# A change to a kernel

A Trainium2 kernel in raw Bass. Each change is traced through the code before it is run; then its result is given, and at the end why.

## The inputs

The reference program's inputs, by name, type and shape:

~~~text
L0_attn_x: float32 [4, 1024, 256]
L0_attn_Wq_down: float32 [256, 1024]
L0_attn_Wk_down: float32 [256, 1024]
L0_attn_Wv_down: float32 [256, 1024]
L0_attn_Wq_up_c: float32 [64, 8]
L0_attn_Wq_up_e: float32 [64, 8]
L0_attn_Wk_up_c: float32 [64, 8]
L0_attn_Wk_up_e: float32 [64, 8]
L0_attn_Wv_up: float32 [64, 16]
L0_attn_Wc: float32 [256, 256]
L0_ffn_gate_weight: float32 [8, 256]
L0_ffn_gate_up_proj: float32 [8, 512, 256]
L0_ffn_down_proj: float32 [8, 256, 256]
L0_ffn_similarity_matrix: float32 [8, 8]
~~~

## The kernel

This version passes the check below. Parts that the changes do not touch are left out, as marked.

~~~python
from contextlib import ExitStack
import numpy as np
import concourse.bass as bass
import concourse.mybir as mybir
F32 = mybir.dt.float32
F32R = mybir.dt.float32r
BF16 = mybir.dt.bfloat16
I32 = mybir.dt.int32
U32 = mybir.dt.uint32
ALU = mybir.AluOpType
ACT = mybir.ActivationFunctionType
AX = mybir.AxisListType
P = 128
# ... lines 14 to 16 left out
class Shapes:
    def __init__(self, x, gate_up, H=16):
        self.B, self.T, self.C = x.shape
        self.N = self.B * self.T
        self.NT = self.N // P
        self.E, f2, _ = gate_up.shape
# ... lines 23 to 28 left out
        self.H = H
        self.DH = self.C // H
# ... lines 31 to 33 left out
        self.engine, self.sem, self.n = engine, sem, 0
# ... lines 35 to 38 left out
class Route:
    def __init__(self, nc, sh, name, ctx, sem, FROM, weight, slot_u, block_expert, begin, started, oh_lo, consts):
        NT, E, NB = sh.NT, sh.E, sh.NB
        sb = lambda n, s, d=F32: ctx.enter_context(nc.sbuf_tensor(f"{name}_{n}", s, d))
        ps = lambda n, s: ctx.enter_context(nc.psum_tensor(f"{name}_{n}", s, F32))
        self.sh, self.FROM, self.weight, self.slot_u, self.block_expert = sh, FROM, weight, slot_u, block_expert
        self.consts, self.NQ, self.CH = consts, len(FROM) - 1, 2 * NT // 8
        self.G = G = max(b - a for a, b in zip(FROM, FROM[1:]))
# ... lines 47 to 50 left out
        self.count, self.carry = sb("count", [P, NT, E], BF16), sb("carry", [P, self.NQ + 1, G, E], BF16)
        self.eq, self.cand, self.rest = (sb(n, [P, G, E]) for n in ("eq", "cand", "rest"))
        self.least, self.top = sb("least", [P, G]), [sb(f"top{k}", [P, NT]) for k in range(2)]
        self.some, self.firsts = sb("some", [P, E]), sb("firsts", [P, E])
        self.mine = sb("mine", [P, G, 2, E])
# ... lines 56 to 71 left out
        assert G * E <= self.TOT and self.ONE + NT // 2 * E <= 512
# ... lines 73 to 87 left out
    def ranks(self, pe, q):
        E, NQ, count, carry, H = self.sh.E, self.NQ, self.count, self.carry, self.sh.NT // 2
        ones_b, upper_b = self.consts["ones_b"], self.consts["upper_b"]
# ... lines 91 to 99 left out
        if q == NQ - 1:
            pe.matmul(self.psR[q][:, self.TOT:self.TOT + E], ones_b[:, :], carry[:, NQ, 0, :], start=True, stop=True)
            for i in range(2):
                m = pe.matmul(self.psR[q][:, self.ONE:self.ONE + H * E], ones_b[:, :], self.oh[:, H * i:H * i + H, 0, :],
# ... lines 104 to 117 left out
    def partitions(self, act, i):
        act.wait_ge(self.hi_made, i + 1)
        tp = self.oh_tp[i % 3]
        act.activation(tp[:, :, 1, :], tp[:, :, 0, :], ACT.Copy, scale=self.consts["p_idx"][:, 0:1]).then_inc(self.p_made, 1)
    def prepare(self, dve, T):
        E, iota_e = self.sh.E, self.consts["iota_e"]
# ... lines 124 to 126 left out
    def choose(self, dve, T, q, k, source):
# ... lines 128 to 130 left out
        T(dve.tensor_reduce(self.top[k][:, at], source, AX.X, ALU.max))
        T(dve.tensor_tensor(self.eq[:, 0:n, :], source, over_e(self.top[k][:, at]), ALU.is_equal))
        T(dve.scalar_tensor_tensor(self.cand[:, 0:n, :], self.eq[:, 0:n, :], -float(E), over_t(self.consts["iota_e8"][:, :]),
                                   ALU.mult, ALU.add))
        T(dve.tensor_reduce(self.least[:, 0:n], self.cand[:, 0:n, :], AX.X, ALU.min))
        T(dve.tensor_tensor(self.oh[:, at, k, :], over_t(self.consts["iota_e"][:, :]), over_e(self.least[:, 0:n]), ALU.is_equal))
    def choices(self, dve, T, q, lg):
# ... lines 138 to 143 left out
        T(dve.tensor_reduce(self.some[:, :], c.rearrange("p t e -> p e t"), AX.X, ALU.add))
        T(dve.tensor_tensor(self.carry[:, q + 1, :, :], self.carry[:, q, :, :],
                            self.some[:, :].unsqueeze(1).to_broadcast([P, self.G, E]), ALU.add))
        dve.engine_nop().then_inc(self.counted, 1)
    def place(self, dve, T, q):
# ... lines 149 to 152 left out
        T(dve.tensor_reduce(self.rank[:, at, :], self.mine[:, 0:n, :, :], AX.X, ALU.add))
# ... lines 154 to 158 left out
    def low_places(self, dve, q):
        sh = self.sh
        for t in range(self.FROM[q], self.FROM[q + 1]):
            for k in range(2):
                m = dve.tensor_scalar(self.low(2 * t + k), self.consts["iota_fb"][:, :], self.lo[:, t, k:k + 1],
                                      float(sh.Y0 // P + t + sh.NT * k), ALU.is_equal, ALU.mult)
        m.then_inc(self.lo_made, 1)
    def block_places(self, dve, i):
        NB = self.sh.NB
# ... lines 168 to 170 left out
        dve.tensor_tensor(self.oh_tp[i % 3][:, :, 0, :], self.consts["iota_b"][:, :].unsqueeze(1).to_broadcast([P, 8, NB]),
# ... lines 172 to 175 left out
    def begins(self, dve, T):
# ... lines 177 to 183 left out
        T(dve.tensor_reduce(self.starts[:, :], self.eqs[:, :, :], AX.X, ALU.add))
    def shift(self, dve, T):
        NT, E = self.sh.NT, self.sh.E
        T(dve.tensor_tensor(self.begin.rearrange("p t k e -> p (t k) e"), self.oh[:, :, :, :].rearrange("p t k e -> p (t k) e"),
                            self.starts[:, :].unsqueeze(1).to_broadcast([P, 2 * NT, E]), ALU.mult))
        T(dve.tensor_reduce(self.begun[:, :, :], self.begin, AX.X, ALU.add))
        T(dve.tensor_tensor(self.hi[:, :, :], self.hi[:, :, :], self.begun[:, :, :], ALU.add))
    def similar(self, dve, T):
        E, H = self.sh.E, self.sh.NT // 2
# ... lines 193 to 195 left out
        T(dve.tensor_reduce(self.firsts[:, :], self.psR[self.NQ - 1][:, self.ONE:self.ONE + H * E].rearrange("p (t e) -> p e t", e=E),
                            AX.X, ALU.add))
# ... lines 198 to 201 left out
        T(dve.tensor_reduce(self.best[:, :], self.simm[:, :, :], AX.X, ALU.max))
        T(dve.tensor_tensor(self.eqs[:, :, :], self.simm[:, :, :], by_e(self.best[:, :]), ALU.is_equal))
        T(dve.scalar_tensor_tensor(self.moved[:, :, :], self.eqs[:, :, :], -float(E), by_j(self.consts["iota_e8"][:, :]),
                                   ALU.mult, ALU.add))
    def slots(self, dve, T):
# ... lines 207 to 211 left out
        T(dve.scalar_tensor_tensor(e[:, :], a, 0.0, self.consts["slot_id"][:, :], ALU.is_equal, ALU.mult))
# ... lines 213 to 218 left out
    def experts(self, dve, T):
        E, NB, iota_e, goal, use = self.sh.E, self.sh.NB, self.consts["iota_e"], self.goal, self.use
        T(dve.tensor_reduce(self.best_j[:, :], self.moved[:, :, :], AX.X, ALU.min))
# ... lines 222 to 226 left out
        T(dve.tensor_tensor(goal[:, :], goal[:, :], iota_e[:, :], ALU.add))
        dve.tensor_copy(self.step[:, 0:1], goal[:, 0:1])
        T(dve.tensor_tensor(self.step[:, 1:], goal[:, 1:], goal[:, 0:E - 1], ALU.subtract))
        T(dve.tensor_tensor(self.started, self.consts["iota_b"][:, :].unsqueeze(2).to_broadcast([P, NB, E]),
                            self.starts[:, :].unsqueeze(1).to_broadcast([P, NB, E]), ALU.is_ge))
        T(dve.tensor_tensor(self.started, self.started, self.step[:, :].unsqueeze(1).to_broadcast([P, NB, E]), ALU.mult))
        T(dve.tensor_reduce(self.be_f[:, :], self.started, AX.X, ALU.add))
        T(dve.tensor_copy(self.block_expert[:, :], self.be_f[:, :]))
    def weights(self, dve, T):
        w = self.weight
        dve.wait_ge(self.odds_done, 1)
        T(dve.tensor_scalar(self.weigh[:, :], self.odds[:, :], 1.0, None, ALU.add))
        T(dve.reciprocal(self.weigh[:, :], self.weigh[:, :]))
# ... lines 240 to 246 stand in the diff
    LAST = 2 * sh.B - 1
    BY_POOL = NG - 1
    with ExitStack() as ctx:
        sb = lambda n, s, d=F32: ctx.enter_context(nc.sbuf_tensor(f"{name}_{n}", s, d))
        room = [0]
        def part(width):
            room[0] += width
            return lent.whole[:, room[0] - width:room[0]]
        raw, wide = part(T), part(T)
        at = room[0]
        part(4 * CC * HALF)
        y_hi, y_lo = ([lent.place(f"{name}_{n}{j}", [CC, HALF], at + (2 * i + j) * CC * HALF, F32R) for j in range(2)]
                      for i, n in enumerate(("y_hi", "y_lo")))
        own = Area(nc, ctx, f"{name}_own", NT * P // 2)
        oh_lo = [own.place(f"{name}_oh_lo0", [NT * P], 0, BF16), lent.place(f"{name}_oh_lo1", [NT * P], at, BF16)]
# ... lines 262 to 267 left out
        psW = ctx.enter_context(nc.psum_tensor(f"{name}_psW", [P, W, 512], F32))
        psQ = ctx.enter_context(nc.psum_tensor(f"{name}_psQ", [P, 512], F32))
        route = Route(nc, sh, name, ctx, sem, (0, NT // 2, NT), weight, slot_u, block_expert, raw[:, 0:2 * NT * E], wide[:, 0:NB * E],
                      [a[:, :] for a in oh_lo], consts)
# ... lines 272 to 278 left out
        cols = lambda g: slice((g % 2) * HALF, (g % 2 + 1) * HALF)
        rows = lambda g: Y[g // 4][:, g // 2 % 2, :, cols(g)]
        first = H * (LAST // 2) + H // 2 * (LAST % 2)
        heads_of = slice(first, first + H // 2)
        GU, DN = 2 * sh.F * CC * E, C * CC * E
        with nc.Block(f"{name}_gate") as block:
            @block.sync
            def _(sp):
                def gate_up(i):
                    k, at = i // 8, slice(i % 8 * GU // 8, (i % 8 + 1) * GU // 8)
                    sp.dma_start(wgu[k][:, at].bitcast(F32), wg_d[k, :, at]).then_inc(gu_in, 16)
                def down(k, i):
                    at = slice(i * DN // 4, (i + 1) * DN // 4)
                    sp.dma_start(wdn[k][:, at].bitcast(F32), wd_d[k, :, at]).then_inc(dn_in, 16)
# ... lines 293 to 308 stand in the diff
                for i in range(4):
                    down(0, i)
                for h in range(4):
                    store(h)
                sp.wait_ge(yhi_done, NG)
                sp.wait_ge(dlo_done, NG - BY_POOL)
                for i in range(4):
                    down(1, i)
                for h in range(4, NG):
                    store(h)
                for j in range(RX):
                    sp.wait_ge(xn_out[j], 16 * len(range(j, NG, RX)))
                sp.wait_ge(wg_in, 16 * 4)
                sp.wait_ge(gu_in, 16 * 12)
# ... lines 323 to 343 left out
            def _(act):
# ... lines 345 to 350 left out
                def deviate(i):
                    at = slice(NT // 2 * i, NT // 2 * (i + 1))
                    act.wait_ge(squared, NT // 2 * (i + 1))
                    act.activation(std[:, at], squares[:, at], ACT.Sqrt, bias=consts["eps"][:, 0:1], scale=1.0 / C
                                   ).then_inc(std_done, 1)
                def square(g):
                    act.wait_ge(x_done, 2 * g + 2)
                    act.wait_ge(lg_done, 2 * g + 2)
                    for t in range(W * g, W * g + W):
                        if t >= 2:
                            act.wait_ge(squared, t - 1)
                        act.activation(psQ[:, t % 2 * C:t % 2 * C + C], X[:, t, :], ACT.Square, bias=lg[:, t, E:E + 1],
                                       accum_out=squares[:, t:t + 1]).then_inc(squared, 1)
                def normal(h):
# ... lines 365 to 367 left out
                    for a in range(W):
                        t = W * h + a
                        act.activation(XN[h % RX][:, a, :], X[:, t, :], ACT.Identity, bias=shift[:, t:t + 1],
# ... lines 371 to 394 left out
            def _(pool):
# ... lines 396 to 400 left out
                def scaled(q, z):
                    at = slice(q * HALF + z * HALF // 2, q * HALF + (z + 1) * HALF // 2)
                    y = Y[LAST // 4][:, LAST // 2 % 2, LAST % 2, q * HALF:(q + 1) * HALF]
# ... lines 404 to 418 left out
                for b, rows_b in enumerate(xg):
                    pool.indirect_dma_start(rows_b[:, :], None, xn_d[:, :],
                                            bass.IndirectOffsetOnAxis(ap=slot_u[:, b, 0:1], axis=0)).then_inc(gathered[b], 16)
            @block.vector
            def _(dve):
# ... lines 424 to 428 left out
                def add(g):
                    for u in range(2):
# ... lines 431 to 433 left out
                        dve.tensor_tensor(X[:, at, :], psW[:, 2 * u:2 * u + 2, 0:C], X[:, at, :], ALU.add).then_inc(x_done, 1)
# ... lines 435 to 472 left out
def first_gate(nc, sh, name, sem, X, weight, middle, x_d, xt_d, gate_d, sim_d, gu_d, dn_d, xn_d, wgu, wdn, slot_u, block_expert,
               spare, consts, xg, gathered):
    NT, E, C, F, CC, NB = sh.NT, sh.E, sh.C, sh.F, sh.CC, sh.NB
# ... lines 476 to 479 left out
    with ExitStack() as ctx:
        sb = lambda n, s, d=F32: ctx.enter_context(nc.sbuf_tensor(f"{name}_{n}", s, d))
        ps = lambda n, s: ctx.enter_context(nc.psum_tensor(f"{name}_{n}", s, F32))
        room = [0]
        def part(width):
            room[0] += width
            return spare[:, room[0] - width:room[0]]
# ... lines 487 to 498 left out
        route = Route(nc, sh, name, ctx, sem, (0, NT // 2, NT), weight, slot_u, block_expert,
                      lg_flat[:, 0:2 * NT * E], lg_flat[:, 0:NB * E], [xt_flat.bitcast(BF16)[:, i * NT * P:(i + 1) * NT * P] for i in range(2)], consts)
# ... lines 501 to 511 left out
        def parts(e):
            half = ng // 2
            for i in range(2):
                at = slice(e * ng + i * half, e * ng + (i + 1) * half)
                yield [w[:, at] for w in wgu]
# ... lines 517 to 523 left out
        with nc.Block(f"{name}_gate") as block:
            @block.sync
            def _(sp):
                def weights(e):
                    sp.dma_start(wgu[1][:, e * ng:(e + 1) * ng].bitcast(F32).rearrange("p (c f) -> p c f", c=CC),
# ... lines 529 to 531 left out
                def load(h):
                    at = slice(W * h, W * h + W)
                    sp.dma_start(X[:, at, :], x_t[:, at, :]).then_inc(x_in[h], 16)
# ... lines 535 to 538 left out
                def store(h):
                    src, made, landed, _, n = row(h)
                    sp.wait_ge(made, n)
# ... lines 542 to 566 left out
            def _(pe):
                def score(h):
# ... lines 569 to 571 left out
                    for c in range(CC):
                        m = pe.matmul(psL[h % 2][0:E, :], middle[:, c, 0:E], xT[h % RT][:, c, :], start=c == 0, stop=c == CC - 1)
                    m.then_inc(scored, 1)
                def back(h):
                    q = route.batch_of(W * h)
                    pe.wait_ge(lgt_done, h + 1)
                    for t in range(W):
                        at = (W * h + t - route.FROM[q]) * E
                        m = pe.transpose(logits[q][:, at:at + E], lgT[h % 2][:, t * P:(t + 1) * P],
                                         consts["ident"][0:E, 0:E])
                    m.then_inc(lg_done, 1)
                pe.wait_ge(gate_in, 16)
                for c in range(CC):
                    m = pe.matmul(psM[:, 0:E], consts["ones"][:, :], gate_w[:, c, :], start=c == 0, stop=c == CC - 1)
# ... lines 586 to 597 left out
            def _(act):
                def deviate(i):
                    at = slice(NT // 2 * i, NT // 2 * (i + 1))
                    act.wait_ge(var_done, NT // 2 * (i + 1))
                    act.activation(std[:, at], mv[:, at, 1], ACT.Sqrt, bias=consts["eps"][:, 0:1]).then_inc(std_done, 1)
                def normal(h):
                    dst, made, landed, before, _ = row(h)
# ... lines 605 to 607 left out
                    for a in range(W):
                        t = W * h + a
                        act.activation(dst[:, a, :], X[:, t, :], ACT.Identity, bias=shift[:, t:t + 1],
                                       scale=rstd[:, t:t + 1]).then_inc(made, 1)
# ... lines 612 to 645 left out
            def _(pool):
# ... lines 647 to 656 left out
                for b, rows in enumerate(xg):
                    pool.indirect_dma_start(rows[:, :], None, xn_d[:, :],
                                            bass.IndirectOffsetOnAxis(ap=slot_u[:, b, 0:1], axis=0)).then_inc(gathered[b], 16)
            @block.vector
            def _(dve):
                T = Seq(dve, route.dvs).then
                def measure(h):
                    dve.wait_ge(x_in[h], 16)
                    for t in range(W * h, W * h + W):
                        dve.bn_stats(stats[:, t, :], X[:, t, :]).then_inc(stat_done, 1)
# ... lines 667 to 677 left out
                def normal(h):
                    dst, made, landed, before, _ = row(h)
                    if before:
                        dve.wait_ge(landed, 16 * before)
                    for a in range(W):
                        t = W * h + a
                        dve.tensor_scalar(dst[:, a, :], X[:, t, :], rstd[:, t:t + 1], shift[:, t:t + 1], ALU.mult, ALU.add
                                          ).then_inc(made, 1)
# ... lines 686 to 689 left out
                dve.memset(middle[:, :, E:sh.M], -1.0 / C)
                dve.wait_ge(summed, 1)
                dve.wait_ge(gate_in, 16)
                dve.scalar_tensor_tensor(middle[:, :, 0:E], psM[:, 0:E].unsqueeze(1).to_broadcast([P, CC, E]), -1.0 / C,
# ... lines 694 to 719 left out
def moe(nc, sh, name, gate, X, weight, out_d, xn_d, ys_d, wgu, wdn, consts, out_done, early, w_d):
    NT, E, C, F, CC, NB = sh.NT, sh.E, sh.C, sh.F, sh.CC, sh.NB
    ctx = ExitStack()
    with ctx:
        sb = lambda n, s, d=F32: ctx.enter_context(nc.sbuf_tensor(f"{name}_{n}", s, d))
        held = []
        def sem(n):
            held.append(nc.alloc_semaphore(f"{name}_{n}"))
            return held[-1]
        slot_u = sb("slot_u", [P, NB, 2], U32)
        block_expert = sb("block_expert", [P, NB], I32)
        R = 4
        xg = [sb(f"xg{j}", [P, C]) for j in range(R)]
# ... lines 733 to 735 left out
        gathered, stored = ([sem(f"{n}{j}") for j in range(R)] for n in ("gathered", "stored"))
        saved = sem("saved") if early is not None else None
        gate(sem, slot_u, block_expert, xg, gathered)
        with ExitStack() as c1:
            sb1 = lambda n, s, d=F32: c1.enter_context(nc.sbuf_tensor(f"{name}_{n}", s, d))
            ps1 = lambda n, s, d=F32: c1.enter_context(nc.psum_tensor(f"{name}_{n}", s, d))
            sem1 = lambda n: c1.enter_context(nc.semaphore(f"{name}_{n}"))
# ... lines 743 to 750 left out
            with nc.Block(f"{name}_experts") as block:
                if early is not None:
                    @block.sync
                    def _(sp):
                        early.load(sp, h_done)
                        n = 0
                        for src, dst, width in ((wgu, w_d[0], CC * 2 * F), (wdn, w_d[1], 2 * CC * C)):
# ... lines 758 to 765 left out
                def _(pool):
                    def gather(b):
                        pool.wait_ge(x_turned, b - R + 1)
                        pool.indirect_dma_start(xg[b % R][:, :], None, xn_d[:, :],
                                                bass.IndirectOffsetOnAxis(ap=slot_u[:, b, 0:1], axis=0)
                                                ).then_inc(gathered[b % R], 16)
                    def scatter(b):
                        pool.wait_ge(y_copied, b + 1)
                        pool.indirect_dma_start(ys_d[:, :], bass.IndirectOffsetOnAxis(ap=slot_u[:, b, 1:2], axis=0),
# ... lines 775 to 783 left out
                def _(pe):
# ... lines 785 to 793 left out
                    def turn_x(b):
                        pe.wait_ge(gathered[b % R], 16 * (b // R + 1))
                        for c in range(CC):
                            m = pe.transpose(psX[b % 2][:, c, :], xg[b % R][:, c * P:(c + 1) * P], consts["ident"][:, :])
                        m.then_inc(x_turned, 1)
                    def gate_and_up(b):
                        if b not in expert:
                            expert[b] = pe.value_load(block_expert[0:1, b:b + 1], min_val=0, max_val=E - 1)
# ... lines 802 to 804 left out
                        three(psG[b % 2][:, :], x_hi[b % 2], x_lo[b % 2], wgu, expert[b] * (CC * 2 * F), 2 * F
                              ).then_inc(gu_done, 1)
                    def turn_h(b):
                        pe.wait_ge(h_done, b + 1)
                        for c in range(CC):
                            m = pe.transpose(psH[b % 2][:, c, :], h[b % 2][:, c * P:(c + 1) * P], consts["ident"][:, :])
# ... lines 811 to 819 left out
                    for b in range(NB + 2):
# ... lines 821 to 824 left out
                        if b + 1 < NB:
                            expert[b + 1] = pe.value_load(block_expert[0:1, b + 1:b + 2], min_val=0, max_val=E - 1)
# ... lines 827 to 852 left out
                def _(dve):
# ... lines 854 to 857 left out
                    if early is not None:
                        early.clear(dve)
# ... lines 860 to 872 left out
        if out_d is None:
            return held
        with ExitStack() as c1:
            sb1 = lambda n, s, d=F32: c1.enter_context(nc.sbuf_tensor(f"{name}_{n}", s, d))
            sem1 = lambda n: c1.enter_context(nc.semaphore(f"{name}_{n}"))
            R, W = 3, 4
# ... lines 879 to 884 left out
            y_t = ys_d[sh.Y0:sh.Y0 + 2 * sh.N, :].rearrange("(k t p) c -> k p t c", k=2, p=P)
            block = c1.enter_context(nc.Block(f"{name}_combine"))
            @block.vector
            def _(dve):
                for t in range(NT):
                    g, j, a = t // W, t // W % R, t % W
                    row = X[:, t, :]
                    if a == 0:
                        dve.wait_ge(got[j], 32 * (g // R + 1))
                    dve.scalar_tensor_tensor(half[t % 2][:, :], yg[0][j][:, a, :], weight[:, 0, t:t + 1], row,
                                             ALU.mult, ALU.add).then_inc(half_done, 1)
                    dve.wait_ge(half_done, t + 1)
                    dve.scalar_tensor_tensor(row, yg[1][j][:, a, :], weight[:, 1, t:t + 1], half[t % 2][:, :],
                                             ALU.mult, ALU.add).then_inc(o_done, 1)
            @block.sync
            def _(sp):
# ... lines 901 to 907 left out
                for g in range(NG):
                    sp.wait_ge(o_done, W * g + W)
                    sp.dma_start(out_t[:, W * g:W * g + W, :], X[:, W * g:W * g + W, :]).then_inc(out_done, 16)
                    if g + R < NG:
                        fetch(g + R)
                sp.wait_ge(out_done, 16 * NG)
HALF = 512
# ... lines 915 to 917 left out
class AttentionWeights:
    def __init__(self, nc, sh, ctx):
        sb = lambda n, s, d=F32: ctx.enter_context(nc.sbuf_tensor(f"a_{n}", s, d))
# ... lines 921 to 933 left out
class Area:
    def __init__(self, nc, ctx, name, words):
        self.nc, self.words = nc, words
        self.whole = ctx.enter_context(nc.sbuf_tensor(name, [P, words], F32))
# ... lines 938 to 940 left out
class Early:
    def __init__(self, nc, sh, ctx, spare, w_d, up_d, wc_d, rope_d):
        self.sh, self.w_d, self.up_d, self.wc_d, self.rope_d = sh, w_d, up_d, wc_d, rope_d
        size = sh.H // 2 * sh.C
        self.down = [spare[:, w * size:(w + 1) * size].rearrange("p (r c) -> p r c", c=sh.C) for w in range(3)]
        at = 3 * size
        self.up = spare[:, at:at + 6 * sh.DH].rearrange("p (w d) -> p w d", w=3)
        at += 6 * sh.DH
        self.wc, self.wct = (spare[:, a:a + sh.CC * sh.C].rearrange("p (c n) -> p c n", c=sh.CC) for a in (at, at + sh.CC * sh.C))
        at += 2 * sh.CC * sh.C
        self.rope = spare[:, at:at + 2 * sh.T].rearrange("p (a t) -> p a t", a=2)
        sem = lambda n: ctx.enter_context(nc.semaphore(f"early_{n}"))
# ... lines 953 to 956 left out
    def load(self, sp, passed):
        DH = self.sh.DH
        for n, w in enumerate((1, 0, 2)):
            sp.wait_ge(passed, 4 * n + 4)
            sp.dma_start(self.down[w][:, :, :], self.w_d[w].rearrange("(r p) c -> p r c", p=P)).then_inc(self.down_in[w], 16)
        sp.wait_ge(passed, 16)
        sp.dma_start(self.rope[:, :, :], self.rope_d.rearrange("a p t -> p a t")).then_inc(self.rope_in, 16)
        for tile, src in zip((self.wc, self.wct), self.wc_d):
            sp.dma_start(tile[:, :, :], src.rearrange("(c p) n -> p c n", p=P)).then_inc(self.wc_in, 16)
        sp.wait_ge(self.up_clear, 1)
        for w in (1, 0, 2):
            for h in range(2):
                at = h * DH
                for piece in self.up_d[w]:
# ... lines 971 to 977 stand in the diff
        VP = [area.place(f"a_VP{b}", [sh.T // P, sh.H, sh.DH + 1], area.WGU1 + b * size)
              for b in range(sh.B - 1)] + [own]
# ... lines 980 to 986 stand in the diff
    ident, w_c, lx = consts["ident"], made.w_c, made.lx
    assert PER == 4 and CC == 2
    with ExitStack() as ctx:
        sb = lambda n, s, d=F32: ctx.enter_context(nc.sbuf_tensor(f"p_{n}", s, d))
        sem = lambda n: ctx.enter_context(nc.semaphore(f"p_{n}"))
        two = lambda n, s, d=F32: [sb(f"{n}{j}", s, d) for j in range(2)]
        ALL = ("ke", "qe", "kc", "qc")
        rope, wc, wct, up, down = early.rope, early.wc, early.wct, early.up, early.down
        w_eff = [sb(f"w_eff{k}", [P, CC, 4 * C + E], F32R) for k in range(2)]
        size = PER * C
        assert CC * HALF == size and 4 * HALF == 2 * size
        place = lambda n, i, s, d=F32: area.place(f"p_{n}", s, i * size if i < 8 else area.WDN + (i - 8) * size, d)
        yg = [[place(f"yg{k}{j}", 8 + NF * k + j, [PER, C]) for j in range(NF)] for k in range(2)]
        XN, part0 = ([place(f"{n}{j}", i + j, [PER, C]) for j in range(2)] for n, i in (("XN", 14), ("part", 0)))
        x_hi, x_lo = ([place(f"{n}{j}", i + j, [CC, HALF], F32R) for j in range(2)] for n, i in (("x_hi", 2), ("x_lo", 4)))
        last = place("last", 6, [4, HALF], F32R)
# ... lines 1003 to 1005 left out
        kept = [spare[:, i * HALF:(i + 1) * HALF].bitcast(F32R) for i in range(12)] + [last[:, i, :] for i in range(4)]
        hi, lo = ({k: [kept[4 * i + 2 * s + j] for j in range(2)] for i, k in enumerate(ALL)} for s in range(2))
        es, t1 = ({k: sb(f"{n}_{k}", [P, HALF]) for k in ("ke", "qe")} for n in ("es", "t1"))
        used = len(VP[:-1]) * sh.T // P * H * (DH + 1)
        t2 = {k: area.place(f"p_t2_{k}", [HALF], area.WGU1 + used + i * HALF) for i, k in enumerate(("ke", "qe"))}
        psT = [ctx.enter_context(nc.psum_tensor(f"p_psT{c}", [P, HALF], F32)) for c in range(CC)]
        psP = [ctx.enter_context(nc.psum_tensor(f"p_psP{j}", [P, HALF], F32)) for j in range(4)]
        psV = [ctx.enter_context(nc.psum_tensor(f"p_psV{u}", [P, HALF], F32)) for u in range(2)]
        fold_ps = [[psP[0], psP[1]], [psP[2], psP[3]], [psV[0], psV[1]]]
        up_in, wc_in, rope_in, down_in = early.up_in, early.wc_in, early.rope_in, early.down_in
# ... lines 1016 to 1024 left out
        y_t = ys_d[sh.Y0:sh.Y0 + 2 * sh.N, :].rearrange("(k t p) c -> k p t c", k=2, p=P)
        FOLDS = [(w, c) for w in (1, 0, 2) for c in range(CC)]
        def fold(n):
# ... lines 1028 to 1032 left out
            return (src.rearrange("p (g k d) -> p k g d", g=H, k=2), made.scale if w == 0 else 1.0,
                    [k[:, c, base:base + 2 * P].rearrange("p (k g d) -> p k g d", k=2, g=H) for k in w_eff])
        nc.clear_and_free_semaphores(held)
        with nc.Block("project") as block:
            @block.sync
            def _(sp):
# ... lines 1039 to 1043 left out
                def store(k, g):
                    j, b, at = g % 2, g // 2, (g % 2) * HALF
                    D = KD if k[0] == "k" else QD
                    for part, tile in enumerate((hi, lo)):
                        row = part * DH + (DH // 2 if k[1] == "e" else 0)
                        sp.dma_start(D[b * H:(b + 1) * H, row:row + DH // 2, at:at + HALF],
# ... lines 1050 to 1070 left out
            def _(pe):
# ... lines 1072 to 1094 left out
                for c in range(CC):
                    for n in range(CC):
                        m = pe.matmul(psT[0][:, c * M:(c + 1) * M], wct[:, n, c * P:(c + 1) * P], middle[:, n, :],
# ... lines 1098 to 1122 left out
            def _(act):
                def first(g):
# ... lines 1125 to 1127 left out
                    for a in range(PER):
                        t = PER * g + a
                        act.activation(part0[g % 2][:, a, :], yg[0][g % NF][:, a, :], ACT.Copy, scale=weight[:, 0, t:t + 1]
                                       ).then_inc(part_done, 1)
                def deviate(g):
                    act.wait_ge(var_done, PER * (g + 1))
                    act.activation(std[:, g, :], mv[g % 2][:, :, 1], ACT.Sqrt, bias=consts["eps"][:, 0:1]
                                   ).then_inc(std_done, 1)
                def normal(g):
# ... lines 1137 to 1139 left out
                    for a in range(PER):
                        act.activation(XN[g % 2][:, a, :], X[:, PER * g + a, :], ACT.Identity, bias=shift[g % 2][:, a:a + 1],
# ... lines 1142 to 1159 left out
                def value_out(g, a):
                    n = PER * g + a
                    act.wait_ge(v_made, n + 1)
                    act.activation(VP[g // 2][:, PER * (g % 2) + a, :, 0:DH], psV[n % 2][:, 0:C].rearrange("p (h d) -> p h d", h=H),
                                   ACT.Copy).then_inc(v_out, 1)
                    act.activation(lx[:, n, 0:E], psV[n % 2][:, C:C + E], ACT.Copy, scale=std[:, g, a:a + 1]).then_inc(v_out, 1)
                for k in range(CC):
                    act.activation(w_eff[0][:, k, 4 * C:4 * C + E], middle[:, k, 0:E], ACT.Copy).then_inc(ghi_done, 1)
# ... lines 1168 to 1189 left out
                act.wait_ge(ones, len(VP))
# ... lines 1191 to 1208 left out
            def _(dve):
                def combine(g):
                    j = g % 2
                    dve.wait_ge(xs_done, g + 1)
                    for a in range(PER):
                        t = PER * g + a
                        dve.scalar_tensor_tensor(X[:, t, :], yg[1][g % NF][:, a, :], weight[:, 1, t:t + 1], X[:, t, :],
                                                 ALU.mult, ALU.add).then_inc(x_done, 1)
                    for a in range(PER):
                        dve.wait_ge(x_done, PER * g + a + 1)
                        dve.bn_stats(stats[j][:, a, :], X[:, PER * g + a, :]).then_inc(counted, 1)
# ... lines 1220 to 1238 left out
                def turn_e(k, g):
                    n = ("ke", "qe").index(k)
                    at = (g % 2) * HALF
                    if g >= 1:
                        dve.wait_ge(summed, 2 * (g - 1) + n + 1)
                    for i, tile in enumerate((t1, t2)):
                        q = NP * g + PACKS.index(k) + i
                        dve.wait_ge(packed, q + 1)
                        dve.tensor_tensor(tile[k][:, :], psP[q % 4][:, :], rope[:, i, at:at + HALF], ALU.mult
# ... lines 1248 to 1261 left out
                dve.tensor_tensor(w_eff[1][:, :, 4 * C:4 * C + E], middle[:, :, 0:E], w_eff[0][:, :, 4 * C:4 * C + E].bitcast(F32),
# ... lines 1263 to 1291 left out
            def _(pool):
                def add(g):
                    pool.wait_ge(part_done, PER * (g + 1))
                    rows = X[:, PER * g:PER * g + PER, :]
# ... lines 1296 to 1308 left out
                pool.memset(made.low[:, :, :], 0.0).then_inc(mask_made, 1)
                pool.memset(made.high[:, :, :], 0.0).then_inc(mask_made, 1)
                for v in VP:
                    pool.memset(v[:, :, :, DH:DH + 1].rearrange("p t h o -> p t (h o)"), 1.0).then_inc(ones, 1)
                pool.wait_ge(mask_made, 2)
                pool.wait_ge(ones, len(VP))
                Q = P // 2
                for g in range(2):
                    rows = slice(Q * g, Q * g + Q)
                    low, high = (lambda s, m=m: m[rows, s, :] for m in (made.low, made.high))
# ... lines 1319 to 1323 left out
                for g in range(2):
                    rows = slice(Q * g, Q * g + Q)
                    top = made.low[rows, 1, 0:Q]
# ... lines 1327 to 1345 left out
class Order:
    LEAD = 14
# ... lines 1348 to 1354 left out
    PER = 9
    def __init__(self, sh):
        self.G = sh.B * sh.H // 2
        self.n = self.PER * self.G
        assert sh.T == 2 * HALF and HALF == 4 * P
        assert sum(n for f in self.FILLS for _, _, n in f) == self.PER * HALF
        assert sum(self.span(*q)[1] for s in self.STEPS for q in s) == self.PER * HALF
        self.at_s, self.at_row, n = [], {}, 0
        for k in range(self.n):
            self.at_s.append(n)
            n += 2
            if k % self.PER == self.ACROSS and k // self.PER + 1 < self.G:
                self.at_row[k // self.PER + 1] = n
                n += 1
    def span(self, qh, kt):
        first = max(kt * P - qh * HALF, 0)
        return first, HALF - first
    def place(self, i, part):
# ... lines 1373 to 1379 stand in the diff
    G, L, PER, at_s, at_row = order.G, order.LEAD, order.PER, order.at_s, order.at_row
    Q, K3, NM, NS, NP, NK, LAG = P // 2, 3 * DH, 2, 3, 5, 4, 3
    ident, mask_low, mask_high = consts["ident"], made.low, made.high
    with ExitStack() as ctx:
        sb = lambda n, s, d=F32: ctx.enter_context(nc.sbuf_tensor(f"h_{n}", s, d))
        sem = lambda n: ctx.enter_context(nc.semaphore(f"h_{n}"))
        QT = [sb(f"QT{r}", [P, T], F32R) for r in range(NK)]
        KT = [area.place(f"h_KT{r}", [T], area.WGU1 - (NK - r) * T, F32R) for r in range(NK)]
        prob = [spare[:, r * 2 * HALF:(r + 1) * 2 * HALF].rearrange("p (h n) -> p h n", h=2) for r in range(NP)]
        part = [sb(f"part{r}", [P, 2, 2, 4]) for r in range(2)]
        least = [sb(f"least{r}", [P, 2, 8]) for r in range(2)]
        row = [sb(f"row{r}", [16, P], F32R) for r in range(2)]
        OT = [sb(f"OT{r}", [P, 2, HALF // 2]) for r in range(2)]
        den, rec = sb("den", [Q, P]), sb("rec", [Q, P])
        raw, wide = (spare[:, at:at + T] for at in (NP * 2 * HALF, NP * 2 * HALF + T))
        psM = [ctx.enter_context(nc.psum_tensor(f"h_psM{j}", [P, 2, HALF], F32)) for j in range(NM)]
        psS = [ctx.enter_context(nc.psum_tensor(f"h_psS{j}", [P, HALF], F32)) for j in range(NS)]
        psO = ctx.enter_context(nc.psum_tensor("h_psO", [P, 2, HALF // 2], F32))
        cleared, m_filled, m_read, least_done, s_filled, s_read, masked, pv_done, o_read, row_done, row_turned = (
            sem(n) for n in ("cleared", "m_filled", "m_read", "least_done", "s_filled", "s_read", "masked",
# ... lines 1400 to 1406 stand in the diff
        of = lambda b: slice(PR * b, PR * (b + 1))
        weights_d, GU = wg_d[0], wg_d.shape[2]
        def masks(k):
            per = sum(1 for i in range(PER) if order.diagonal(i))
            return per * (k // PER) + sum(1 for i in range(k % PER + 1) if order.diagonal(i))
        with nc.Block("heads") as block:
            @block.sync
            def _(sp):
                def load(p):
                    r = p % NK
                    if p >= NK:
                        sp.wait_ge(s_filled, at_s[PER * (p - NK) + PER - 1] + 2)
                    for h in range(2):
                        k, q = (tile[r][64 * h:64 * h + K3, :].bitcast(F32) for tile in (KT, QT))
                        sp.dma_start(k[0:DH, :], KD[2 * p + h, 0:DH, :]).then_inc(loaded[r], 16)
                        sp.dma_start(k[DH:K3, :], KD[2 * p + h, :, :]).then_inc(loaded[r], 16)
                        sp.dma_start(q[0:2 * DH, :], QD[2 * p + h, :, :]).then_inc(loaded[r], 16)
                        sp.dma_start(q[2 * DH:K3, :], QD[2 * p + h, 0:DH, :]).then_inc(loaded[r], 16)
# ... lines 1425 to 1432 left out
                def store(p):
                    sp.wait_ge(o_read, p + 1)
                    for h in range(2):
                        for z in range(2):
                            j = 2 * h + z
                            sp.dma_start(OD[2 * p + h, :, :].rearrange("d (q z c) -> d q z c", q=2, z=2)[:, :, z, :],
                                         OT[p % 2][32 * j:32 * j + 32, :, :]).then_inc(o_out[p % 2], 16)
                def denominators(b):
                    for r in range(2):
                        sp.wait_ge(o_out[r], 64 * (PH // 2) * (b + 1))
                    sp.dma_start(den[:, :], OD[of(b), DH, :].rearrange("h (s t) -> h s t", t=P)).then_inc(den_in, 16)
                def results(b):
                    if b >= 1:
                        sp.wait_ge(y_done, 4 * b)
                    sp.dma_start(raw[:, :], OD[of(b), 0:DH, :]).then_inc(y_in, 16)
                def keep(b):
                    sp.wait_ge(rec_done, b + 1)
                    sp.dma_start(RD[of(b), :].rearrange("h (s t) -> h s t", t=P), rec[:, :]).then_inc(rec_out, 16)
                def spread(b):
                    sp.wait_ge(rec_out, 16 * (b + 1))
                    sp.dma_start(wide[:, :], RD[of(b), :].unsqueeze(1).to_broadcast([PR, DH, T])).then_inc(y_in, 16)
                def fetch(i):
                    at = slice(i * GU // 8, (i + 1) * GU // 8)
                    sp.dma_start(wgu[0][:, at].bitcast(F32), weights_d[:, at]).then_inc(wg_in, 16)
# ... lines 1457 to 1460 left out
                for p in range(G):
                    b, m = p // PH - 1, p % PH
                    if p == 0:
                        sp.wait_ge(ones[NK - 1], 2)
                    if p + NK - 1 < G:
                        load(p + NK - 1)
                    if p >= 1:
                        store(p - 1)
                    if p + 1 < G:
                        move(p + 1)
                    if b >= 0 and m == 0:
                        denominators(b)
                    if b >= 0 and m == 1:
                        results(b)
                        keep(b)
                    if b >= 0 and m == 2:
                        spread(b)
# ... lines 1478 to 1485 stand in the diff
                    rows = slice(Q * h, Q * h + Q)
                    for s in range(2):
                        m = pe.matmul(out[:, h, at + Q * s:at + Q * s + Q], mask_low[rows, s, :], mask_high[rows, s, :],
                                      start=False, stop=s == 1)
                    return m
                def most(k):
                    p, i = k // PER, k % PER
                    r, out = p % NK, psM[k % NM]
                    if i == 0:
                        pe.wait_ge(loaded[r], 128 * (p // NK + 1))
                    if k >= NM:
                        pe.wait_ge(m_read, k - NM + 1)
                    at = 0
                    for qt, first, n in order.FILLS[i]:
# ... lines 1500 to 1509 left out
                def score(k):
# ... lines 1511 to 1514 left out
                    for n, (qh, kt) in enumerate(order.STEPS[i]):
                        first, width = order.span(qh, kt)
                        at = order.place(i, n)
                        for h in range(2):
# ... lines 1519 to 1522 left out
                            m = pe.matmul(psS[x % NS][:, at:at + width], KT[r][rows, kt * P:(kt + 1) * P],
                                          QT[r][rows, qh * HALF + first:(qh + 1) * HALF], start=True, stop=True)
# ... lines 1525 to 1530 left out
                def values(k):
# ... lines 1532 to 1538 left out
                    for step, n in order.VALUES[i]:
# ... lines 1540 to 1542 left out
                        for h in range(2):
                            for z in range(2):
                                j = 2 * h + z
                                src = prob[(k - i + step) % NP][:, h, at:at + width]
                                m = pe.matmul(psO[32 * j:32 * j + DH + 1, qh, first // 2:HALF // 2],
                                              VP[p // PR][:, kt, 2 * (p % PR) + h, :],
# ... lines 1549 to 1559 left out
                for k in range(order.n):
# ... lines 1561 to 1563 left out
                    if k % PER == order.ACROSS and k // PER + 1 < G:
# ... lines 1565 to 1572 left out
            def _(act):
# ... lines 1574 to 1577 left out
                def out(p):
                    act.wait_ge(pv_done, p + 1)
                    if p >= 2:
                        act.wait_ge(o_out[p % 2], 64 * (p // 2))
                    act.activation(OT[p % 2][:, :, :], psO[:, :, :], ACT.Copy).then_inc(o_read, 1)
                act.wait_ge(row_turned, 1)
                row_of(psS[NS - 1], 0).then_inc(row_done, 1)
                for k in range(order.n):
# ... lines 1586 to 1590 left out
                    if i == order.ACROSS and p + 1 < G:
# ... lines 1592 to 1596 left out
                out(G - 1)
# ... lines 1598 to 1603 left out
            def _(dve):
# ... lines 1605 to 1608 left out
                for k in range(order.n):
# ... lines 1610 to 1613 left out
                    for qt, first, n in order.FILLS[i]:
                        out = least[r][:, :, qt] if qt < 4 else part[r][:, first // HALF, :, qt - 4]
                        m = dve.tensor_reduce(out, psM[k % NM][:, :, at:at + n], AX.X, ALU.max, negate=True)
# ... lines 1617 to 1625 left out
            def _(pool):
# ... lines 1627 to 1630 left out
                def scaled(b, q, z):
                    if q == 0 and z == 0:
                        pool.wait_ge(y_in, 32 * (b + 1))
                    at = slice(q * HALF + z * HALF // 2, q * HALF + (z + 1) * HALF // 2)
                    y = Y[b // 4][:, b // 2 % 2, b % 2, q * HALF:(q + 1) * HALF].rearrange("p (t z c) -> p t z c", z=2, c=Q)[:, :, z, :]
# ... lines 1636 to 1649 left out
def make_constants(nc, sh, ctx):
    NT, E, NB = sh.NT, sh.E, sh.NB
    sb = lambda n, s, d=F32: ctx.enter_context(nc.sbuf_tensor(n, s, d))
# ... lines 1653 to 1659 left out
    with nc.semaphore("made") as made, nc.Block("constants") as block:
        @block.gpsimd
        def _(pool):
            pool.memset(c["ident"][:, :], 0.0).then_inc(made, 1)
            pool.memset(c["ones"][:, :], 1.0).then_inc(made, 1)
# ... lines 1665 to 1670 left out
            pool.iota(c["p_idx"][:, :], [[0, 1]], 0, 1, **small)
            pool.wait_ge(made, 2)
            pool.affine_select(c["ident"][:, :], c["ident"][:, :], [[-1, P]], ALU.not_equal, 1.0, 0, 1)
            pool.memset(c["ones_b"][:, :], 1.0).then_inc(made, 1)
            pool.iota(c["iota_fb"][:, :], [[1, P]], 0, 0, **small)
            pool.wait_ge(made, 3)
            pool.affine_select(c["upper_b"][:, :], c["ones_b"][:, :], [[1, P]], ALU.is_gt, 0.0, 0, -1)
    return c
def program(nc, sh, x, x_turned, wq_down, wk_down, wv_down, ups, wc, gate, gate_up, down, sim, rope, out):
    GU, DN = sh.E * sh.CC * 2 * sh.F, sh.E * sh.CC * sh.C
    dram = lambda n, s: nc.dram_tensor(n, s, F32).ap()
    xn, ys = dram("xn", [sh.N, sh.C]), dram("ys", [sh.Y0 + 2 * sh.N, sh.C])
    wg_d, wd_d = dram("wg_d", [2, P, GU]), dram("wd_d", [2, P, DN])
    OD, RD = dram("a_OD", [sh.B * sh.H, 32, sh.T]), dram("a_RD", [sh.B * sh.H, sh.T])
# ... lines 1685 to 1691 stand in the diff
        X = sb("X", [P, sh.NT, sh.C])
        weight, middle = sb("weight", [P, 2, sh.NT]), sb("middle", [P, sh.CC, sh.M])
        area = Area(nc, ctx, "area", 2 * GU + 2 * DN)
        area.WGU1, area.WDN = GU, 2 * GU
        wgu = [area.place(f"wgu{k}", [GU], k * GU, F32R) for k in range(2)]
        wdn = [area.place(f"wdn{k}", [DN], area.WDN + k * DN, F32R) for k in range(2)]
        assert sh.B == 4 and 2 * sh.CC * sh.T == DN
        Y = [area.place(f"Y{k}", [2, sh.CC, sh.T], area.WDN + k * DN) for k in range(2)]
        def first(sem, slot_u, block_expert, xg, gathered):
            first_gate(nc, sh, "m1", sem, X, weight, middle, x, x_turned, gate, sim, gate_up, down, xn, wgu, wdn, slot_u,
                       block_expert, spare, consts, xg, gathered)
        held = moe(nc, sh, "m1", first, X, weight, None, xn, ys, wgu, wdn, consts, out_done, early, (wg_d, wd_d))
# ... lines 1704 to 1711 stand in the diff
    freqs = np.arange(T, dtype=np.float32)[:, None] * inv[None, :]
    emb = np.concatenate((freqs, freqs), axis=-1)
    sign = np.where(np.arange(D) % 2 == 0, np.float32(-1), np.float32(1))
    tables = np.stack((np.cos(emb), np.sin(emb) * sign)).astype(np.float32)
    return np.tile(tables.transpose(0, 2, 1), (1, H, 1))
def kernel(**inputs):
    import concourse.bacc as bacc
    from concourse.bass_utils import run_bass_kernel_spmd
    a = {k[3:]: np.asarray(v) for k, v in inputs.items()}
    x = a["attn_x"]
    sh = Shapes(x, a["ffn_gate_up_proj"])
    given = {
        "x": x.reshape(sh.N, sh.C), "x_turned": x.reshape(sh.N, sh.C).T,
        "wq_down": a["attn_Wq_down"].T, "wk_down": a["attn_Wk_down"].T, "wv_down": a["attn_Wv_down"].T,
# ... lines 1726 to 1728 left out
        "gate": a["ffn_gate_weight"].T, "gate_up": a["ffn_gate_up_proj"].transpose(0, 2, 1),
        "down": a["ffn_down_proj"].transpose(0, 2, 1), "sim": a["ffn_similarity_matrix"],
        "rope": rope_tables(sh.T, sh.DH // 2, sh.H),
# ... lines 1732 to 1737 left out
    program(nc, sh, d["x"], d["x_turned"], d["wq_down"], d["wk_down"], d["wv_down"], ups, (d["wc"], d["wc_turned"]), d["gate"], d["gate_up"],
            d["down"], d["sim"], d["rope"], out)
    r = run_bass_kernel_spmd(nc, [given], core_ids=[0])
    return r.results[0]["out"].reshape(sh.B, sh.T, sh.C)
~~~

## The check

Each version is built for the chip and then run in the instruction-level simulator with its race detector on. The run must end, and the outputs must be finite and agree with the reference within bounds. A version can fail by a data race, a semaphore race, a deadlock, NaN or inf, wrong values, a read of memory that it has not written, or a refusal by the build. The simulator fills memory that was never written with NaN and refuses most reads of bytes that still belong to an earlier tile. The race detector takes semaphore waits and drains, with what follows from them, as order. Queue order serves between TensorE's matmuls and transposes, except in the row-tile case below; on another engine it does not order a compute instruction's write after an earlier compute instruction's read, whatever the distance. It also counts as data races, when nothing orders them, two engines on one PSUM bank and 32-partition quadrant, reads included; two matmuls from different row tiles of one tiling mode into one bank and quadrant; and two Pool instructions in which different Q7 cores both read or both write the same 16 partitions, the cores being counted from each operand's start partition. A wait on an engine's compute instruction covers its earlier compute instructions. Most reads of SBUF or PSUM bytes last written under another tensor's name are refused, padding included.

## Change 1, to the kernel above

~~~diff
--- before.py
+++ after.py
@@ -240,7 +240,7 @@
         T(dve.tensor_scalar(w[:, 0, :], self.weigh[:, :], 0.5, None, ALU.mult))
         T(dve.tensor_tensor(w[:, 1, :], w[:, 0, :], self.odds[:, :], ALU.mult))
 def second_gate(nc, sh, name, sem, X, lx, Y, weight, OD, RD, w_c, sim_d, wg_d, wd_d, xn_d, wgu, wdn, slot_u, block_expert,
-                lent, consts, xg, gathered, wg_in):
+                lent, consts, xg, gathered, wg_in, o_out):
     NT, E, C, CC, NB, T, H, DH = sh.NT, sh.E, sh.C, sh.CC, sh.NB, sh.T, sh.H, sh.DH
     W, RX, Q, M = 4, 3, P // 2, sh.M
     NG, CE = NT // W, C + M
@@ -293,16 +293,16 @@
                 def store(h):
                     sp.wait_ge(xn_done, W * (h + 1))
                     sp.dma_start(xn_t[:, W * h:W * h + W, :], XN[h % RX][:, :, :]).then_inc(xn_out[h % RX], 16)
+                for r in range(2):
+                    sp.wait_ge(o_out[r], 64 * (sh.B * H // 4))
                 sp.dma_start(den[0:Q, :], OD[heads_of, DH, :].rearrange("h (s t) -> h s t", t=P)).then_inc(den_in, 16)
                 sp.dma_start(raw[:, :], OD[heads_of, 0:DH, :]).then_inc(y_in, 16)
                 route.similarities(sp, sim_d)
-                gate_up(4)
-                gate_up(5)
                 sp.wait_ge(rec_done, 1)
                 sp.dma_start(RD[heads_of, :].rearrange("h (s t) -> h s t", t=P), rec[0:Q, :]).then_inc(rec_out, 16)
                 sp.wait_ge(rec_out, 16)
                 sp.dma_start(wide[:, :], RD[heads_of, :].unsqueeze(1).to_broadcast([H // 2, DH, T])).then_inc(y_in, 16)
-                for i in range(6, 16):
+                for i in range(4, 16):
                     gate_up(i)
                 sp.wait_ge(yhi_done, NG // 2)
                 sp.wait_ge(plo_done, CC * NG // 2)
@@ -971,7 +971,7 @@
                     width = piece.shape[1]
                     sp.dma_start(self.up[64 * h:64 * h + 64, w, at:at + width], piece).then_inc(self.up_in, 16)
                     at += width
-def attention(nc, sh, X, weight, middle, ys_d, OD, RD, made, Y, area, wgu, wg_d, wg_in, early, spare, consts, held):
+def attention(nc, sh, X, weight, middle, ys_d, OD, RD, made, Y, area, wgu, wg_d, wg_in, o_out, early, spare, consts, held):
     with ExitStack() as ctx:
         own = ctx.enter_context(nc.sbuf_tensor("a_VP", [P, sh.T // P, sh.H, sh.DH + 1], F32))
         size = sh.T // P * sh.H * (sh.DH + 1)
@@ -980,7 +980,7 @@
         dram = lambda n, s: nc.dram_tensor(n, s, F32).ap()
         QD, KD = (dram(f"a_{n}", [sh.B * sh.H, 2 * sh.DH, sh.T]) for n in ("QD", "KD"))
         project(nc, sh, X, weight, middle, ys_d, VP, QD, KD, made, area, early, spare, consts, held)
-        heads(nc, sh, VP, QD, KD, OD, RD, Y, made, area, wgu, wg_d, wg_in, spare, consts)
+        heads(nc, sh, VP, QD, KD, OD, RD, Y, made, area, wgu, wg_d, wg_in, o_out, spare, consts)
 def project(nc, sh, X, weight, middle, ys_d, VP, QD, KD, made, area, early, spare, consts, held):
     C, CC, H, DH, T, PR, E, M = sh.C, sh.CC, sh.H, sh.DH, sh.T, sh.H // 2, sh.E, sh.M
     NG, PER, NP, NF = sh.N // HALF, HALF // P, len(PACKS), 3
@@ -1373,7 +1373,7 @@
         return sum(self.span(*q)[1] for q in self.STEPS[i][:part])
     def diagonal(self, i):
         return [self.place(i, n) for n, (qh, kt) in enumerate(self.STEPS[i]) if kt * P >= qh * HALF]
-def heads(nc, sh, VP, QD, KD, OD, RD, Y, made, area, wgu, wg_d, wg_in, spare, consts):
+def heads(nc, sh, VP, QD, KD, OD, RD, Y, made, area, wgu, wg_d, wg_in, o_out, spare, consts):
     B, T, CC, H, DH = sh.B, sh.T, sh.CC, sh.H, sh.DH
     PR = H // 2
     order = Order(sh)
@@ -1400,7 +1400,6 @@
                              "pv_done", "o_read", "row_done", "row_turned"))
         loaded, ones = ([sem(f"{n}{r}") for r in range(NK)] for n in ("loaded", "ones"))
         moved = [sem(f"moved{r}") for r in range(2)]
-        o_out = [sem(f"o_out{r}") for r in range(2)]
         den_in, rec_done, rec_out, y_done = (sem(n) for n in ("den_in", "rec_done", "rec_out", "y_done"))
         y_in = sem("y_in")
         PH = PR // 2
@@ -1478,8 +1477,6 @@
                     if m == 3 and p < 4 * PH:
                         fetch(p // PH)
                 store(G - 1)
-                for r in range(2):
-                    sp.wait_ge(o_out[r], 64 * (G // 2))
             @block.tensor
             def _(pe):
                 def masked_scores(out, h, at):
@@ -1685,7 +1682,7 @@
     with ExitStack() as ctx:
         sb = lambda n, s, d=F32: ctx.enter_context(nc.sbuf_tensor(n, s, d))
         consts = make_constants(nc, sh, ctx)
-        out_done, wg_in = (ctx.enter_context(nc.semaphore(n)) for n in ("out_done", "wg_in"))
+        out_done, wg_in, *o_out = (ctx.enter_context(nc.semaphore(n)) for n in ("out_done", "wg_in", "o_out0", "o_out1"))
         lent = Area(nc, ctx, "spare", SPARE)
         spare = lent.whole
         early = Early(nc, sh, ctx, spare, (wq_down, wk_down, wv_down), ups, wc, rope)
@@ -1704,8 +1701,8 @@
         made = AttentionWeights(nc, sh, ctx)
         def second(sem, slot_u, block_expert, xg, gathered):
             second_gate(nc, sh, "m2", sem, X, made.lx, Y, weight, OD, RD, made.w_c, sim, wg_d, wd_d, xn, wgu, wdn, slot_u,
-                        block_expert, lent, consts, xg, gathered, wg_in)
-        attention(nc, sh, X, weight, middle, ys, OD, RD, made, Y, area, wgu, wg_d, wg_in, early, spare, consts, held)
+                        block_expert, lent, consts, xg, gathered, wg_in, o_out)
+        attention(nc, sh, X, weight, middle, ys, OD, RD, made, Y, area, wgu, wg_d, wg_in, o_out, early, spare, consts, held)
         moe(nc, sh, "m2", second, X, weight, out, xn, ys, wgu, wdn, consts, out_done, None, None)
 def rope_tables(T, D, H):
     inv = np.float32(1.0) / np.float32(10000.0) ** (np.arange(0, D, 2, dtype=np.float32) / np.float32(D))
~~~

### Trace

1. Hunks in order.
- `second_gate` gains a parameter `o_out`.
- Its sync queue gains two waits, `sp.wait_ge(o_out[r], 64 * (sh.B * H // 4))`, before the `den` and `raw` loads from `OD`. `gate_up(4)` and `gate_up(5)` move from before the `rec_done` wait into `range(4, 16)`, touching `wgu`, `gu_in`.
- `attention` and `heads` pass `o_out` through, in two signatures and one call.
- `heads` no longer creates `o_out`, and loses the two waits after `store(G - 1)`. The buffers concerned are `OT[0]`, `OT[1]` and DRAM `OD`.
- `program` creates `o_out0` and `o_out1` and hands them to both users.

2. Names and arguments. `out_done, wg_in, *o_out` takes a generator of four names, so `o_out` is a list of two. In `attention` the signature order `wg_in, o_out, early` matches the call in `program`. `heads` has `wg_in, o_out, spare` on both sides. `second_gate` takes it last, as called. No mismatch.

3. Counts. Each `store(p)` issues 2 x 2 = 4 DMAs, each adding 16 to `o_out[p % 2]`, so 64 per pair. With B = 4 and H = 16, G = 4 * 16 // 2 = 32.
- First: `store(0)` brings `o_out[0]` to 64.
- Middle: p = 15 brings `o_out[1]` to 8 * 64 = 512.
- Last: p = 31 brings `o_out[1]` to 1024, p = 30 brings `o_out[0]` to 1024.
The new threshold is 64 * (64 // 4) = 1024, equal to the old 64 * (32 // 2). It is the full total, so no partial completion can meet it. The semaphores are made in `program`, start there, and only the stores raise them. In `heads` the thresholds 64 * (p // 2) and 64 * (PH // 2) * (b + 1) are unchanged. No hang arises from a short count.

4. Could the loads of `OD` see missing data? `den` and `raw` are issued by sp after both waits at 1024, so all eight DMAs of pairs 30 and 31 have landed. The Trainium skill page on DMA asks for exactly this wait on the issuing engine. The printed readers of `OD` in the second gate are these two loads. The DRAM side closes.

5. The moved `gate_up` pieces. Indices 4 to 15 are still 12 DMAs, matching `sp.wait_ge(gu_in, 16 * 12)`. Their destinations in `wgu[0]` (4, 5) are as before, and the issue comes later than before, still after the heads block. Between them and the old place stand `rec_done` and `rec_out`; `rec_done` follows `den_in`, whose load precedes it on sp. Nothing printed there needs pieces 4 and 5. Closed, at a possible cost in time.

6. The wait removed from `heads` also covered something other than `OD`: the source of the store, `OT[p % 2][32 * j:32 * j + 32, :, :]`. Who now guarantees that those reads are over before the SBUF is given away? `OT = [sb(f"OT{r}", ...)]` is entered in the `ExitStack` of `heads`, so it is freed when `heads` returns. `a_VP` is freed when `attention` returns. Then `moe(..., "m2", ...)` allocates into the freed range.

7. Which stores can be in flight at that return? Within `heads`, `out(31)` on act waits `o_out[1]` >= 64 * 15 = 960, which covers store 29. `out(30)` waits `o_out[0]` >= 960, store 28. The last `denominators` is at p = 28, b = 6, needing 64 * 2 * 7 = 896. So the completions of stores 30 and 31, both `OT` buffers, are awaited nowhere in `heads`. Leaving the block aligns the engines, but sp has only issued the DMAs. The skill page on DMA puts about 2 µs of fixed cost per DMA, mostly completion, and names the completion semaphore as the order an author has.

8. Where does `OT` lie, taking stack allocation as the nested contexts suggest? From the point where `attention` begins, per partition:
- `a_VP`: 8 * 16 * 17 * 4 = 8704 B.
- four `QT`: 16384 B, to 25088.
- `part` 2 x 64, `least` 2 x 64: to 25344.
- `row` 2 x 512: to 26368.
- `OT0` 26368 to 28416, `OT1` 28416 to 30464.
`KT`, `prob`, `raw`, `wide` live in `area` and `spare` and add nothing.

9. What does m2 put there? From the same start: `slot_u` and `block_expert` (12 * NB bytes), `xg` 4 x 1024 = 4096 B, then `own` at NT * P // 2 = 2048 words = 8192 B. `XN` has RX = 3 tiles of W x C, 4096 B each, 12288 B if it is in a stack tensor; its declaration is left out. That is 12288 B without `XN`, or 24576 B with it, plus the NB terms. Then come `lg`, `squares`, `std` and the `Route` tensors `count`, `carry`, `eq`, `cand`, `rest`, `mine`, `oh`, `oh_tp` with three slots of [8, 2, NB]. The exact offsets are in omitted lines, yet the total must pass well over 26 KB and 30 KB, so gate tensors lie over `OT0` and `OT1`.

10. Are the writers of those gate tensors behind the new sp wait? The wait sits on sp alone and passes order only through `den_in`, `y_in` and later sp DMAs. The last half-head group needs these. The earlier row groups work from `Y`, already filled by `heads`: `square(g)` waits on `x_done` and `lg_done`, `add(g)` on matmul results, and `route.prepare` and the pool queue have no printed tie to `o_out`. Vector writes to routing state in `route.prepare` can therefore begin while stores 30 and 31 still read `OT`. No other printed `o_out` wait exists in the gate. The pair is a DMA read of `OT` against a compute write to the same bytes under a new name, unordered.

11. Could it show as another kind first? A late store read might meet foreign bytes (G) or send wrong numbers to `OD` (F), but the absent order itself is a data race on any schedule the detector follows. Two more live semaphores are no visible limit issue, and total SBUF use is unchanged.

12. Weighing: counts, DRAM order and the prefetch move hold. The certain loss is the guard on the lifetime of `OT0` and `OT1`; what stays uncertain is only which m2 tensor lands there and whether its first writer is by chance behind sp. The forecast is a data race in SBUF between the last `OT` stores and early writes of the second gate.

Verdict before the run: it fails with a data race (chance of passing: 17 in 100).

### Result

The version read memory that it had not written, or went out of bounds.

~~~text
RuntimeError: Attempt to read data for sbuf tensor h_OT1 (id: 157) accessed memory that's potentially conflicting with
  - m2_below (line 42, 
~~~

## Trying a fix

Steps 6 to 9 found it: `h_OT1` is `OT[1]`, whose stack bytes outlive their owner only in a store still reading; `m2_below` now holds bytes there. The message is cut after `line 42`. `OT` needs bytes that nothing rewrites before sp's two `o_out` waits.

~~~diff
--- before.py
+++ after.py
@@ -1390,5 +1390,5 @@
         least = [sb(f"least{r}", [P, 2, 8]) for r in range(2)]
         row = [sb(f"row{r}", [16, P], F32R) for r in range(2)]
-        OT = [sb(f"OT{r}", [P, 2, HALF // 2]) for r in range(2)]
+        OT = [area.place(f"h_OT{r}", [2, HALF // 2], area.WDN - (2 - r) * HALF) for r in range(2)]
         den, rec = sb("den", [Q, P]), sb("rec", [Q, P])
         raw, wide = (spare[:, at:at + T] for at in (NP * 2 * HALF, NP * 2 * HALF + T))
~~~

Both tiles take the last 1024 words of `wgu[1]`. The three placed `VP` tiles end at word 6528 and `t2`, dead in `heads`, already needs 1024 more, so they fit. In the gate only `gate_up` pieces rewrite them, queued on sp after both `o_out` waits. Stack use falls by 4096 B. The risk is an omitted user of that tail, perhaps the earlier save of `wgu`, or a second early-released buffer; both seem unlikely. Chance of passing: 86 in 100.

The patched version passed the check.

The run confirms that the build accepts the placement and that the check passes; the patched version was not run on a chip. On the printed lines it cures the fault. The moved waits and the later `gate_up` pieces stay as change 1 has them. With the patch, the `gate_up` loads into the tail of `wgu[1]` have to stay behind sp's `o_out` waits. That no left-out line writes this tail rests on the pass.

## Why change 1 failed

The deciding rule is the check's: most reads of SBUF or PSUM bytes last written under another tensor's name are refused. In the passing kernel the two waits after `store(G - 1)` in `heads` kept the reads of `OT` ahead of the release of its SBUF. After the change the new waits bind the sync queue, and a gate write on another engine need not pass them. The lines that declare and write `m2_below` are left out; that its writer came before the store's read is taken from the message, not from a printed line.

A chip would be exposed too: the Trainium skill's DMA page gives only the completion semaphore as order, so `OD` could receive overwritten values. Not run on a chip.

The trace in hindsight. The cause was reached in steps 6 to 10; the label was wrong. Step 11 states "the absent order itself is a data race on any schedule the detector follows" and ranks it above the refused read. That was assumed. A late store's source read falls under the rule on names when it is executed, so the refused read deserved at least equal rank.



The counts of 1024, 960 and 896 and the offsets 26368, 28416 and 30464 recount correctly under the stack allocation assumed in step 8.

To carry over. When a completion wait for DMAs out of SBUF is moved past the end of the scope that owns their source, check what the next scope allocates there and whether its writers pass the moved wait. If the new tensor has another name, weigh the refused read beside the data race.
